# A change to a kernel

A Trainium2 kernel in Tile. Each change is traced through the code before it is run; then its result is given, and at the end why.

## The kernel

This version passes the check below. Parts that the changes do not touch are left out, as marked.

~~~python
import itertools
import math
from contextlib import ExitStack
import numpy as np
import concourse.bass as bass
import concourse.tile as tile
from concourse import mybir
from concourse._compat import with_exitstack
F32 = mybir.dt.float32
F16 = mybir.dt.float16
BF16 = mybir.dt.bfloat16
F32R = mybir.dt.float32r
I32 = mybir.dt.int32
AF = mybir.ActivationFunctionType
ALU = mybir.AluOpType
AX = mybir.AxisListType
PSUM = bass.MemoryType.PSUM
P = 128
C = 128
V = 3 * C
R_CUT = 1.4415
N_RBF = 20
EPS = 1e-05
MAGIC = 12582912.0
TWO_PI = float(np.nextafter(np.float32(2.0 * math.pi), np.float32(0.0)))
NORM = 0.5 * math.sqrt(2.0 / R_CUT)
FEAT = 32
BIAS_ROWS = 65
CARRY = 4
CHUNK = 512
TPC = CHUNK // P
# ... lines 32 to 37 stand in the diff
KEPT = P - 2 * MARGIN
LOW = 256
PARTS = 5
PACK = 4096.0
REC = 8
GROUP = 4
LEAD = 3
LAG = 2
def by_component(ap):
    return ap.rearrange("p (k c) -> p k c", k=3)
class Shared:
    pass
@with_exitstack
def gnn_resnorm(
    ctx: ExitStack,
    tc: tile.TileContext,
    x: bass.AP,
    src: bass.AP,
    dst: bass.AP,
    edge_attr: bass.AP,
    edge_weight: bass.AP,
    w1: bass.AP,
    b1: bass.AP,
    w2: bass.AP,
    b2: bass.AP,
    w3: bass.AP,
# ... lines 64 to 71 left out
):
    nc = tc.nc
    n_nodes, width = x.shape
    n_edges = src.shape[0]
    NB = -(-n_nodes // P)
    tail = n_nodes - (NB - 1) * P
    NCH = -(-n_edges // CHUNK)
    NGR = -(-NCH // CPG)
    NCP = NGR * CPG
    sh = Shared()
    sh.x, sh.src, sh.dst, sh.edge_attr, sh.edge_weight, sh.out = (
        x, src, dst, edge_attr, edge_weight, out,
    )
    sh.n_nodes, sh.width, sh.n_edges, sh.NB, sh.tail = n_nodes, width, n_edges, NB, tail
    sh.NCH, sh.NGR, sh.NCP = NCH, NGR, NCP
    const = ctx.enter_context(tc.tile_pool(name="const", bufs=1))
    fields = ctx.enter_context(tc.tile_pool(name="fields", bufs=1))
    sh.counts = fields.tile([P, NB, NGR * GSPAN + REACH - GSPAN], F16, name="counts")
    edges = sh.counts.rearrange("s a n -> s (a n)")[:NCP, : 10 * CHUNK].bitcast(F32)
    sh.att_r, sh.src_r, sh.wgt_r = (
        edges[:, a * CHUNK : (a + n) * CHUNK] for a, n in ((0, 3), (3, 1), (4, 1))
    )
# ... lines 94 to 97 left out
    full = n_edges // CHUNK
    rest = n_edges - full * CHUNK
    def load_edges(t, ap, per=1):
        flat = ap if per == 1 else ap.rearrange("e k -> (e k)")
        n = full * CHUNK * per
        nc.sync.dma_start(t[:full, :], flat[:n].rearrange("(c e) -> c e", e=CHUNK * per))
        if rest:
            nc.sync.dma_start(
                t[full : full + 1, : rest * per], flat[n:].rearrange("(o e) -> o e", o=1)
# ... lines 107 to 109 left out
    unfilled = full // 32 * 32
    nc.vector.memset(sh.att_r[unfilled:, :], 0.0)
    def numbers(shape, pattern, base, step, name):
        t = const.tile(shape, F32, name=name)
        nc.gpsimd.iota(
            t, pattern=pattern, base=base, channel_multiplier=step,
# ... lines 116 to 119 left out
    assert all(0 <= inside - (SHARE * c - MARGIN) < WIN for c in range(full, NCP))
# ... lines 121 to 123 left out
    first_last = slice(0, 3, 2)
    three = bias_f.rearrange("(r q) f -> r q f", q=32)[:, 0, :]
    nc.sync.dma_start(three[:, :V], b3.rearrange("(o f) -> o f", o=1).to_broadcast([3, V]))
    for h in range(2):
        nc.sync.dma_start(
            three[:, V + h * C : V + (h + 1) * C],
            bu2.rearrange("(h o c) -> h o c", o=1, c=C)[2 * h].to_broadcast([3, C]),
        )
    sh.nodes = const.tile([P, NB * width], F32, name="nodes")
    sh.xt = sh.nodes.rearrange("p (b f) -> p b f", f=width)
    size = CPG * (V + 2 * C)
    sh.more = const.tile([P, 3 * size], F32, name="more")
    sh.rooms = [
        t[:, k * size : (k + 1) * size].rearrange("p (t f) -> p t f", t=CPG)
        for t, n in ((sh.more, 3), (sh.nodes, 2)) for k in range(n)
    ]
    last = n_nodes + MARGIN - (NB - 1) * P
    warm = const.tile([P, 1], F32, name="warm")
    nc.vector.memset(warm, 0.0)
    nc.vector.memset(sh.xt[last // 32 * 32 :, NB - 1, :], 0.0)
# ... lines 144 to 149 left out
    load_all_nodes(nc.scalar, slice(V, width))
# ... lines 151 to 158 left out
    load_all_nodes(nc.gpsimd, slice(0, V))
    def load(engine, ap, shape, name):
        t = const.tile(shape, F32, name=name)
        engine.dma_start(t, ap)
        return t
    sh.h_t = const.tile([C, NB * P], F32, name="h_t")
    sh.w1_sb = load(nc.sync, w1, [C, C], "w1_sb")
    sh.b1_sb = load(nc.sync, b1.rearrange("(p o) -> p o", o=1), [C, 1], "b1_sb")
    sh.w3_sb = load(nc.sync, w3, [C, V], "w3_sb")
# ... lines 168 to 170 left out
    w2_sb = const.tile([P, V + CARRY], F32)
    nc.vector.memset(w2_sb, 0.0)
    for i in range(GROUP):
        nc.gpsimd.dma_start(w2_sb[i * FEAT : i * FEAT + N_RBF, :V], w2)
        nc.gpsimd.dma_start(
            w2_sb[i * FEAT + N_RBF : i * FEAT + N_RBF + 1, :V], b2.rearrange("(o f) -> o f", o=1)
        )
    sh.w2_sb = w2_sb
    sh.u_sb = load(nc.gpsimd, u, [C, C], "u_sb")
    sh.v_sb = load(nc.gpsimd, v, [C, C], "v_sb")
    sh.wu1_sb = load(nc.gpsimd, wu1.rearrange("(h p) f -> p h f", p=C), [C, 2, C], "wu1_sb")
    sh.bu1_sb = load(nc.gpsimd, bu1.rearrange("(p o) -> p o", o=1), [C, 1], "bu1_sb")
    sh.wu2_sb = load(
        nc.gpsimd, wu2.rearrange("p (h c) -> p h c", c=C)[:, first_last, :], [C, 2, C], "wu2_sb"
    )
    sh.b3, sh.bu2 = b3, bu2
# ... lines 187 to 194 left out
    sh.ones_r = const.tile([BIAS_ROWS, P], BF16, name="ones_r")
    nc.vector.tensor_copy(sh.ones_r, ones[:BIAS_ROWS, :])
    nc.vector.tensor_scalar(half_n, half_n, 0.5, None, op0=ALU.mult)
    sh.ones, sh.ident, sh.lane, sh.part, sh.half_n = ones, ident, lane, part, half_n
    row_i = front.tile([P, 1], I32)
    nc.vector.tensor_copy(row_i, part)
    nc.vector.tensor_scalar(row_i, row_i, -WIN, None, op0=ALU.bitwise_and)
# ... lines 202 to 207 left out
    nc.vector.tensor_scalar(w2_sb[:, V:], lane[:, :CARRY], own, None, op0=ALU.is_equal)
    nc.vector.scalar_tensor_tensor(
        place[:, 0:1], place[:, 2:3], float(SHARE - WIN) / WIN, part, op0=ALU.mult, op1=ALU.add
# ... lines 211 to 217 left out
    sh.sel = const.tile([P, 2, P], F32, name="sel")
# ... lines 219 to 226 left out
    nc.vector.tensor_scalar(ends[:, 1:2], ends[:, 1:2], float(WIN - 1), None, op0=ALU.is_gt)
# ... lines 228 to 234 left out
    sh.carried = fields.tile([P, NGR, TPC * CPG, CARRY], F32, name="carried")
    sh.attr, sh.local = sh.carried[:, :, :, :3], sh.carried[:, :, :, 3]
    sh.weight = fields.tile([P, NGR, TPC * CPG], F32, name="weight")
    sh.src_i = fields.tile([P, NGR, TPC * CPG], I32, name="src_i")
    sh.src_f = fields.tile([P, NGR, TPC * CPG], F32, name="src_f")
    def by_tile(ps, t, col, per, to, bufs=2):
# ... lines 241 to 244 left out
        nc.scalar.copy(
            to.rearrange("p g (i j) -> p i g j", i=TPC),
            tp[:, :, :NCP].rearrange("p i (g j) -> p i g j", j=CPG),
# ... lines 248 to 253 left out
        s_t = front.tile([C, 4 * P], F32, name="s_t", bufs=3)
        nc.vector.tensor_copy(s_t[:, : n * P], tp[:, : n * P])
        s_ts.append(s_t)
    def inner_layer(s_t, b0, n):
        hp = ps_front.tile([C, 4 * P], F32, name="pp", bufs=4)
        nc.tensor.matmul(hp[:, : n * P], sh.w1_sb, s_t[:, : n * P], start=True, stop=True)
        nc.scalar.activation(
            sh.h_t[:, b0 * P : (b0 + n) * P], hp[:, : n * P], AF.Silu, bias=sh.b1_sb
        )
    sh.by_tile = by_tile
    by_tile(ps_front, local_r, 0, 1, sh.local, 1)
    sh.table1 = tc.dram_tile([NB * P, V + 2 * C], F32, name="table1")
    sh.table2 = tc.dram_tile([NB * P, width], F32, name="table2")
    def make_rows(b0, n):
        row = sh.rooms[b0 // 4]
        for b in range(b0, b0 + n):
            pp = ps_front.tile([P, 4 * P], F32, name="pp", bufs=4)[:, :V]
            nc.tensor.matmul(pp, sh.ones_r, sh.bias[:, :V], start=True, stop=False)
            nc.tensor.matmul(
                pp, sh.h_t[:, b * P : (b + 1) * P], sh.w3_sb, start=False, stop=True
            )
            table_row(nc, sh, pp, b, row[:, b - b0, :])
    def make_sources(step):
        if step == 0:
            nc.vector.tensor_scalar(
                sh.src_r, sh.src_r.bitcast(I32), float(MARGIN), None, op0=ALU.add
# ... lines 280 to 285 stand in the diff
        turn_s(*span)
    inner_layer(s_ts[0], *spans[0])
    sh.bias = const.tile([BIAS_ROWS, V + 2 * C], BF16, name="bias")
    def split_bias(cols):
        left = bias_f[:BIAS_ROWS, cols]
        nc.vector.tensor_copy(sh.bias[:, cols], left)
        nc.vector.tensor_sub(left, left, sh.bias[:, cols])
        for row in range(32, BIAS_ROWS, 32):
            nc.vector.tensor_copy(sh.bias[row : row + 1, cols], bias_f[row : row + 1, cols])
        low_row = slice(BIAS_ROWS - 1, BIAS_ROWS)
        nc.vector.tensor_sub(
            sh.bias[low_row, cols], bias_f[low_row, cols], sh.bias[low_row, cols]
        )
    split_bias(slice(0, V))
    inner_layer(s_ts[1], *spans[1])
    turn_s(*spans[2])
    assert len(spans) == 3
    make_rows(*spans[0])
    make_sources(0)
    inner_layer(s_ts[2], *spans[2])
    make_rows(*spans[1])
    make_sources(1)
    make_rows(*spans[2])
    split_bias(slice(V, V + 2 * C))
    front_scope.close()
    misses_v = nc.values_load(missed_i[0:1, 0:1], min_val=0, max_val=n_edges)
# ... lines 312 to 318 left out
def by_sixteen(n):
    whole = n // 16 * 16
    return [(first, end) for first, end in ((0, whole), (whole, n)) if end > first]
def load_nodes(engine, sh, to, first, end, cols, at=0):
    low, high, node = places(sh, first)
    if end > first + 1:
        n = P * (end - first)
        engine.dma_start(
            to[:, first - at : end - at, cols],
# ... lines 328 to 330 left out
    for i, j in by_sixteen(high - low):
        engine.dma_start(to[low + i : low + j, first - at, cols], sh.x[node + i : node + j, cols])
def turns(nc, rbf, r, half_n, n):
# ... lines 334 to 336 left out
    nc.vector.tensor_mul(
        turn[:, :, :N_RBF],
        ratio[:, :, None].to_broadcast([P, n, N_RBF]),
        half_n[:, None, :].to_broadcast([P, n, N_RBF]),
# ... lines 341 to 350 left out
def damp(nc, rbf, r, wave, basis, n):
# ... lines 352 to 357 left out
    nc.vector.tensor_mul(
        basis[:, :, :N_RBF],
        wave[:, :, :N_RBF],
        cut[:, :, None].to_broadcast([P, n, N_RBF]),
    )
def second_table(tc, sh):
    nc = tc.nc
    NB, width, x1, ident = sh.NB, sh.width, sh.x1, sh.ident
    with tc.tile_pool(name="upd1", bufs=1) as one, tc.tile_pool(
        name="upd2", bufs=1
    ) as two, tc.tile_pool(name="ps_upd", bufs=1, space=PSUM) as ps_upd:
# ... lines 369 to 403 left out
        for b in range(NB):
# ... lines 405 to 421 left out
            nc.vector.tensor_mul(
                row[:, :V].rearrange("p (c k) -> p c k", k=3),
                vu[:, b, :].rearrange("p (c k) -> p c k", k=3),
                s13[:, 0, :, None].to_broadcast([P, C, 3]),
# ... lines 426 to 449 left out
def first_table(tc, sh):
    nc = tc.nc
    NB = sh.NB
    with tc.tile_pool(name="node1", bufs=1) as one, tc.tile_pool(
        name="node2", bufs=2
    ) as two, tc.tile_pool(name="ps_node", bufs=2, space=PSUM) as ps_node:
        s_t = one.tile([C, NB * P], F32)
        h_t = one.tile([C, NB * P], F32)
        for b0 in range(0, NB, 4):
            n = min(4, NB - b0)
            cols = slice(b0 * P, (b0 + n) * P)
# ... lines 461 to 469 left out
            nc.tensor.matmul(pp, sh.ones_r, sh.bias[:, :V], start=True, stop=False)
            nc.tensor.matmul(pp, h_t[:, b * P : (b + 1) * P], sh.w3_sb, start=False, stop=True)
            table_row(nc, sh, pp, b, two.tile([P, V + 2 * C], F32, name="row"))
def table_row(nc, sh, pp, b, row):
    nc.scalar.copy(row[:, V:], pp[:, C:])
    nc.vector.tensor_mul(
        row[:, :V].rearrange("p (k c) -> p k c", k=3),
        sh.xt[:, b, :V].rearrange("p (c k) -> p k c", k=3),
        pp[:, None, :C].to_broadcast([P, 3, C]),
    )
    nc.sync.dma_start(sh.table1[b * P : (b + 1) * P, :], row)
def windowed(tc, sh):
    nc = tc.nc
    NB, NGR, NCH, width = sh.NB, sh.NGR, sh.NCH, sh.width
    lane, ident = sh.lane, sh.ident
    last_rows = sh.n_edges - (NCH - 1) * CHUNK
    NP = NB * P
    BANK = 512
    EPG = TPC * CPG
    CASTS = 2
    assert NP == PARTS * LOW and P == 2 * GSPAN and WIN == 2 * SHARE and NGR == 2 * NB
    assert NB * width == 2 * CPG * (V + 2 * C)
    assert LOW == 2 * P and PARTS * REACH <= BANK and sh.n_nodes + MARGIN <= NP
    def lanes(g, i, j):
        c = g * CPG + j
# ... lines 495 to 501 stand in the diff
        return [j for j in range(CPG) if lanes(g, i, j)]
    def runs(g, i):
        out = []
        for j in tiles(g, i):
            if out and lanes(g, i, out[-1][-1]) == lanes(g, i, j):
                out[-1].append(j)
# ... lines 508 to 513 stand in the diff
        return max(i for i in range(TPC) if lanes(g, i, j))
    resid = tc.dram_tile([NP, width], F32, name="resid")
    spilled = tc.dram_tile([(NB + 2) * P, width], F32, name="spilled")
    counts = sh.counts
    by_group = counts.rearrange("s (p h) n -> s h p n", h=2)
    with tc.tile_pool(name="msg", bufs=4) as pool, tc.tile_pool(
        name="rbf", bufs=1
    ) as rbf, tc.manual_schedule(), ExitStack() as banks:
        number = pool.tile([P, LOW], F16, name="number", bufs=1)
        nc.gpsimd.iota(
            number, pattern=[[1, LOW]], base=0, channel_multiplier=0,
            allow_small_or_imprecise_dtypes=True,
        )
        turn = pool.tile([P, 2, N_RBF, EPG], F32, name="turn", bufs=1)
        upper, lower = (
            pool.tile([P, NB, width], F32R, name=name, bufs=1) for name in ("upper", "lower")
        )
        NE = NGR * EPG
        every = sh.weight.rearrange("p g t -> p (g t)")
        inv = pool.tile([P, V], F32, name="vv", bufs=1)[:, :NE]
        ratio = pool.tile([P, NE], F32, name="ratio", bufs=1)
        quarter = pool.tile([P, 1], F32, name="quarter", bufs=1)
        eps = pool.tile([P, 1], F32, name="eps", bufs=1)
        fade = pool.tile([P, NE], F32, name="fade", bufs=1)
        src_f = sh.src_f.rearrange("p g t -> p (g t)")
        low = pool.tile([P, NE], F32, name="low", bufs=1)
# ... lines 540 to 561 left out
        def split_sources(step):
            if step == 0:
                floors(part, LOW)
                nc.vector.scalar_tensor_tensor(
                    column, part[:, :, None].to_broadcast([P, NE, 2]), float(WIN),
                    sh.local.rearrange("p g t -> p (g t)")[:, :, None].to_broadcast([P, NE, 2]),
# ... lines 568 to 581 left out
        sums = {1: pool.tile([P, width], F32, name="sums_1", bufs=2)}
        nc.gpsimd.memset(sums[1][P - WIN :, :], 0.0)
        def work():
            return ps_work.tile([P, BANK], F32, name="work")
        rows_of, msgs, onehots, turned, hots, spread = {}, {}, {}, {}, {}, {}
# ... lines 587 to 589 left out
        def gather(t, behind=None):
            g, i = batches[t]
            rows_t = next(rooms)
            for j in tiles(g, i):
                n = lanes(g, i, j)
                got = nc.gpsimd.indirect_dma_start(
                    out=rows_t[:n, j, :],
                    out_offset=None,
                    in_=sh.table1,
                    in_offset=bass.IndirectOffsetOnAxis(
                        ap=sh.src_i[:n, g, i * CPG + j : i * CPG + j + 1], axis=0
                    ),
                )
                if behind is not None and j == 0:
                    tc.add_manual_dep(
                        got.ins, behind.ins.name, sync,
                        reason="so that rows come while PE is ahead of DVE",
                    )
            rows_of[t] = rows_t
        def make_turns(g, n, part):
            shape = [P, n, N_RBF, EPG]
            args = turn[:, :n].rearrange("p g n t -> p (g n t)")
            if part == 0:
                share = ratio[:, g * EPG : (g + n) * EPG].rearrange("p (g t) -> p g t", t=EPG)
                nc.vector.tensor_mul(
                    turn[:, :n], share[:, :, None, :].to_broadcast(shape),
                    sh.half_n[:, None, :, None].to_broadcast(shape),
# ... lines 617 to 625 left out
                nc.scalar.activation(args, args, AF.Sin, scale=TWO_PI)
        wholes = {}
        basis = pool.tile([P, EPG, FEAT], F32, name="basis", bufs=1)
        nc.gpsimd.memset(basis[:, :, N_RBF:], 0.0)
        nc.gpsimd.memset(basis[:, :, N_RBF], 1.0)
        def make_basis(g):
            nc.vector.tensor_mul(
                basis[:, :, :N_RBF],
                turn[:, (g + 1) % 2 if g else 0].rearrange("p n t -> p t n"),
                fade[:, g * EPG : (g + 1) * EPG, None].to_broadcast([P, EPG, N_RBF]),
            )
        def carry(g):
            nc.scalar.copy(basis[:, :, N_RBF + 1 : N_RBF + 1 + CARRY], sh.carried[:, g])
        def turn_basis(g):
            tp = work()
            for i in range(TPC):
                nc.tensor.transpose(
                    tp[:, i * P : (i + 1) * P],
                    basis[:, i * CPG : (i + 1) * CPG, :].rearrange("p t f -> p (t f)"), ident,
                )
            turned[g] = pool.tile([P, TPC, P], F32, name="basis_t", bufs=2)
            nc.scalar.copy(turned[g].rearrange("p i e -> p (i e)"), tp)
        def make_hot(t):
            hots[t] = pool.tile([P, CPG, WIN], F32, name="hot", bufs=2)
            for js, n, m in runs(*batches[t]):
                shape = [m, n, WIN]
# ... lines 652 to 658 stand in the diff
            spread[t] = pool.tile([P, CPG, 3, WIN], F32, name="spread", bufs=2)
            for js, n, m in runs(*batches[t]):
                shape = [m, n, 3, WIN]
# ... lines 662 to 668 stand in the diff
            onehots[t] = pool.tile([P, CPG, P], F16, name="one", bufs=3)
            for j in tiles(g, i):
                e = g * EPG + i * CPG + j
                nc.scalar.activation(
                    onehots[t][:, j, :], number[:, :P], AF.Abs, bias=low[:, e : e + 1]
                )
        def mark_sources(t):
            g, i = batches[t]
            for j in tiles(g, i):
                e = g * EPG + i * CPG + j
                one = onehots[t][:, j, :]
                nc.scalar.activation(
                    one, one, AF.Relu, scale=less[:, e : e + 1], bias=worth[:, e : e + 1]
                )
        def edge_factors(t):
            g, i = batches[t]
# ... lines 685 to 691 stand in the diff
        def messages(t):
            g, i = batches[t]
# ... lines 694 to 707 stand in the diff
            g, i = batches[t]
            pair = pool.tile([P, CPG, PARTS * WIN], F16, name="pair", bufs=2)
            for js, n, m in runs(g, i):
                e = g * EPG + i * CPG + js.start
                shape = [m, n, PARTS * WIN // 2, 2]
                nc.vector.tensor_tensor(
                    pair[:m, js, :].rearrange("p t (l h) -> p t l h", h=2),
                    number[:m, : PARTS * WIN].rearrange("p (l h) -> p l h", h=2)[
                        :, None
                    ].to_broadcast(shape),
                    column[:m, e : e + n, None, :].to_broadcast(shape),
                    op=ALU.is_equal,
                )
            pairs[t] = pair
        def add_messages(t):
            g, i = batches[t]
            if i == 0:
                aggs[g] = ps_sum.tile([P, width], F32, name="agg")
            agg, msg, js = aggs[g], msgs.pop(t), tiles(g, i)
            for j in js:
                m = lanes(g, i, j)
                nc.tensor.matmul(
                    agg[j * WIN : (j + 1) * WIN, :], hots[t][:m, j, :],
                    msg[:m, j, :width], start=(i == 0), stop=False, skip_group_check=True,
                )
            for c in range(3):
                for j in js:
                    m = lanes(g, i, j)
                    nc.tensor.matmul(
                        agg[j * WIN : (j + 1) * WIN, c * C : (c + 1) * C],
                        spread[t][:m, j, c, :], msg[:m, j, width:],
                        start=False, stop=(i == last_tile(g, j) and c == 2),
                        skip_group_check=True,
                    )
        def count_links(t):
            g, i = batches[t]
            if i == 0:
                adjs[g] = ps_sum.tile([P, BANK], F32, name="adj")
            adj, one, pair, js = adjs[g], onehots.pop(t), pairs.pop(t), tiles(g, i)
            to = adj[:, : PARTS * REACH].rearrange("s (p n) -> s p n", n=REACH)
            for j in js:
                m = lanes(g, i, j)
                at = j * SHARE
                nc.tensor.matmul(
                    to[:, :, at : at + WIN], one[:m, j, :],
                    pair[:m, j, :].rearrange("e (p n) -> e p n", n=WIN),
                    start=(i == 0 and j == js[0]), stop=(i == last_tile(g, j)),
                    skip_group_check=True,
                )
        def close_group(g):
            agg, rows = aggs.pop(g), group_rows(g)
            if g % 2 == 0:
                assert rows == P
# ... lines 761 to 769 stand in the diff
            high = pool.tile([P, PARTS, REACH], F32, name="high", bufs=1)[:, :, : reach(g)]
            nc.scalar.activation(high, adj, AF.Identity, scale=1.0 / PACK, bias=magic[:, 0:1])
            both = pool.tile([P, 2, PARTS, REACH], F16, name="both", bufs=1)[:, :, :, : reach(g)]
            nc.scalar.activation(both[:, 1], high, AF.Identity, bias=magic[:, 1:2])
            boths[g] = both
            if g % 2 and g + 2 < NGR:
# ... lines 776 to 781 stand in the diff
                both[:, 0], both[:, 1], -PACK, links(g), op0=ALU.mult, op1=ALU.add
            )
            del adjs[g]
        def keep_counts(g):
            both = boths.pop(g)
            new = REACH - GSPAN if g else 0
            nc.vector.tensor_copy(
                by_group[:, :, :, g * GSPAN + new : g * GSPAN + reach(g)], both[:, :, :, new:]
            )
            if g:
                to = by_group[:, :, :, g * GSPAN : (g + 1) * GSPAN - (2 * GSPAN - REACH)]
                nc.vector.tensor_add(to, to, both[:, :, :, : REACH - GSPAN])
        boths = {}
        def reach(g):
            return tiles(g, 0)[-1] * SHARE + WIN
        def links(g):
            return adjs[g][:, : PARTS * REACH].rearrange("s (p n) -> s p n", n=REACH)[:, :, : reach(g)]
        x1s = {}
        blks = {}
        def sum_block(b, k):
            if k == 0:
                blks[b] = (
                    work() if b < NB - 1 else ps_sum.tile([P, BANK], F32, name="begun")
                )
            nc.tensor.matmul(
                blks[b], sh.sel[:, k, :], sums.pop(2 * b + k), start=(k == 0), stop=(k == 1)
            )
        node_x = pool.tile([P, width], F32, name="node_x", bufs=1)
        nc.gpsimd.memset(node_x, 0.0)
# ... lines 811 to 817 stand in the diff
            x1 = pool.tile([P, width], F32, name="x1", bufs=2)
            nc.vector.tensor_add(
                x1[:, :V].rearrange("p (c k) -> p k c", k=3),
                xb[:, :V].rearrange("p (c k) -> p k c", k=3),
                by_component(blk[:, :V]),
            )
            nc.vector.tensor_add(x1[:, V:], xb[:, V:], blk[:, V:])
            x1s[b] = x1
        def keep_rest(b):
            both = sh.h_t[:, :width]
            nc.vector.tensor_add(both, x1s[b], node_x)
            nc.sync.dma_start(resid[b * P : (b + 1) * P, :], both)
        upd = {}
        by_vector = NB - 2, NB - 1
        def turn_nodes(b):
            tp = work()
            for i in range(4):
                nc.tensor.transpose(
                    tp[:, i * P : (i + 1) * P], x1s[b][:, i * C : (i + 1) * C], ident
                )
            x_t = pool.tile([P, 4, P], F32, name="x_t", bufs=1)
            nc.scalar.copy(x_t.rearrange("p i n -> p (i n)"), tp)
            upd[b] = [x_t]
        def times_u(b):
            (x_t,) = upd[b]
            vu_p = work()
# ... lines 844 to 850 left out
        def times_uv(b):
# ... lines 852 to 862 left out
        def over_parts(out, flat, first):
            parts = flat.rearrange("p (c k) -> p k c", k=3)
            for k in range(3):
                lhs, rhs = (parts[:, k, :], ident) if first else (ident, parts[:, k, :])
# ... lines 867 to 874 left out
        def lengths(b):
# ... lines 876 to 882 left out
        def root(b):
# ... lines 884 to 887 left out
        def hidden(b):
# ... lines 889 to 893 left out
        def curve(b):
# ... lines 895 to 902 left out
        def factors(b):
# ... lines 904 to 911 left out
        def scale_row(b):
            vu, vv, h_t, s1 = upd[b]
            row = x1s[b][:, :V]
            nc.vector.tensor_mul(
                row.rearrange("p (c k) -> p c k", k=3),
                vu.rearrange("p (c k) -> p c k", k=3),
                s1[:, :, None].to_broadcast([P, C, 3]),
            )
        def dot_row(b):
# ... lines 921 to 940 left out
        def part_row(b, k):
            cols = slice(0, width if b < NB - 1 else V)
# ... lines 943 to 947 left out
        accs, rest = {}, {}
        ACCS = 1 + 2 + CPG
        def accumulator(b):
# ... lines 951 to 958 left out
            return eb[:, b - 3, :]
# ... lines 960 to 970 left out
        def load_rest(first):
# ... lines 972 to 974 left out
            for k in range(n):
                b = first + k
                rest[b] = to[:, k, :]
        def add_begun(bs):
            for b in bs:
                for part in partial.pop(b):
                    nc.gpsimd.tensor_add(rest[b], rest[b], part)
        casts = {}
        def cast_counts(copy, name, bufs, size, blocks):
            to = pool.tile([P, size, P], F32R, name=name, bufs=bufs)
            n = 0
            for begin, end, b, wide in blocks:
                m = (end - begin) * wide
                view = counts[:, begin:end, b * P : (b + wide) * P]
                if wide > 1:
                    assert end == begin + 1
                    view = view.rearrange("s a (b n) -> s (a b) n", n=P)
                copy(to[:, n : n + m, :], view)
                for k in range(m):
                    casts[(begin, b + k) if wide > 1 else (begin + k, b)] = to[:, n + k, :]
                n += m
        def products(acc, b, first, end, start, stop):
            for a in range(first, end):
                for k, rows in enumerate((upper, lower)):
                    nc.tensor.matmul(
                        acc, casts[a, b], rows[:, a, :],
                        start=(start and a == first and k == 0),
                        stop=(stop and a == end - 1 and k == 1),
                    )
        begun, partial = {}, {}
        def begin_out(chain, a):
            b, begin, end = chain
            if a == begin:
                accs[b] = ps_sum.tile([P, BANK], F32, name="begun")
            products(accs[b], b, a, a + 1, a == begin, a == end - 1)
            if a == end - 1:
# ... lines 1011 to 1014 left out
        def add_out(b, first, end):
# ... lines 1016 to 1018 left out
            products(accs[b], b, first, end, new, end == NB)
        ending = {}
        def end_out(b):
            row = rest.pop(b)
# ... lines 1023 to 1027 left out
            scale = pool.tile([P, 2], F32, name="scale")
            nc.scalar.activation(scale[:, 0:1], moments[:, 1:2], AF.Sqrt, bias=eps)
            nc.scalar.activation(scale[:, 1:2], moments[:, 0:1], AF.Identity, scale=-1.0)
            ending[b] = row, scale, moments[:, 0:1]
        def norm_out(b, engine=None):
            row, scale, mean = ending.pop(b)
            nc.vector.reciprocal(scale[:, 0:1], scale[:, 0:1])
            if engine is None:
                nc.scalar.activation(scale[:, 1:2], scale[:, 1:2], AF.Identity, scale=scale[:, 0:1])
                nc.scalar.activation(
                    row, row, AF.Identity, scale=scale[:, 0:1], bias=scale[:, 1:2]
                )
            else:
                engine.tensor_scalar(
                    row, row, mean, scale[:, 0:1], op0=ALU.subtract, op1=ALU.mult
                )
            low, high, node = places(sh, b)
            for i, j in by_sixteen(high - low):
                nc.sync.dma_start(sh.out[node + i : node + j, :], row[low + i : low + j, :])
        last_step = {}
        for t, (g, _) in enumerate(batches):
            last_step[g] = t
        first, early, late, dve = {}, {}, {}, {}
        def at(when, step, rank, fn, *args):
            when.setdefault(step, []).append((rank, fn, args))
        for g in range(NGR):
# ... lines 1054 to 1060 stand in the diff
                at(early, t, 5, mark_sources, t + 1)
        for g in range(1, NGR, 2):
            base, n = 4 * g - 4, min(2, NGR - g)
            at(dve, max(0, base - 3), 4, make_turns, g, n, 0)
            at(dve, max(0, base - 2), 5, make_turns, g, n, 1)
            at(dve, base - 1 if base else 1, 6, make_turns, g, n, 2)
            at(dve, base + 1, 7, make_turns, g, n, 3)
            at(dve, base + 2, 5, make_basis, g)
            at(early, base + 2, 7, carry, g)
            at(first, base + 3, 1, turn_basis, g)
            if n > 1:
                at(dve, base + 3, 4, make_basis, g + 1)
                at(early, base + 3, 7, carry, g + 1)
                at(early, base + 5, 1, turn_basis, g + 1)
        begins, ends = [], {}
        for b in range(NB):
            begin = last_step[2 * b + 1] + 1
            begins.append(begin)
            if b < NB - 1:
                assert begin == 8 * b + 8
                at(late, begin, 1, sum_block, b, 0)
                at(first, begin + 1, 1, sum_block, b, 1)
                links_at = (
                    (dve, 1, 1, take_block), (dve, 4, 3, keep_rest), (early, 3, 6, turn_nodes),
                    (early, 4, 1, times_u), (late, 4, 1, times_uv), (late, 5, 1, lengths),
                    (first, 6, 3, root), (late, 6, 1, hidden), (first, 7, 1, curve),
                    (late, 7, 1, factors), (dve, 8, 1, scale_row),
# ... lines 1088 to 1095 stand in the diff
                    (early, 2, 1, times_u), (late, 2, 1, times_uv), (late, 3, 1, lengths),
                    (first, 4, 3, root), (early, 4, 1, hidden), (first, 5, 1, curve),
                    (early, 5, 1, factors), (dve, 6, 1, scale_row),
                    (dve, 6, 1, dot_row),
# ... lines 1100 to 1106 stand in the diff
                at(when, begin + step, rank, fn, b)
            when, step, rank = last
# ... lines 1109 to 1115 stand in the diff
                parts = ((dve, end, 9),) * 2 if b < NB - 1 else ((dve, end - 1, 2),)
            for k, (when, step, rank) in enumerate(parts):
                at(when, step, rank, part_row, b, k)
        chains = (
            (0, 0, 3), (1, 0, 3), (2, 0, 3), (3, 0, 4), (4, 0, 4), (5, 0, 5),
            (0, 3, 5), (1, 3, 5), (6, 0, 6), (2, 3, 6), (7, 0, 7), (3, 4, 7),
        )
        row_order = sorted(chains)
        for b, _, end in row_order:
            begun[b] = end
        units = [(chain, a) for chain in chains for a in range(*chain[1:])]
        slots = (
            (0, early), (1, late), (2, late), (3, late), (4, early),
            (4, late), (5, late), (6, late), (7, early), (7, late),
        )
        after = 0
        free_slots = [(8 * c + step, when) for c in range(4, NB) for step, when in slots]
        for chain, a in units:
            ready = max(ends[a] + 4, last_step[2 * chain[0] + 1] + 4, after)
            while free_slots[0][0] < ready:
                free_slots.pop(0)
            step, when = free_slots.pop(0)
            if a == chain[1]:
                block = (a, chain[2], chain[0], 1)
                at(dve, step - 1, 9, cast_counts, nc.scalar.copy, "cast", CASTS, NB - 1, [block])
            at(when, step, 8, begin_out, chain, a)
            after = step + 1 if a == chain[2] - 1 else step
        free = last_step[NGR - 1] + 2
        at(dve, NT - 3, 8, load_rest, 0)
        for k, first_row in enumerate(range(0, len(chains), 5)):
            at(dve, NT - 2 + k, 8, load_begun, first_row)
        at(dve, NT + 1, 8, load_rest, 5)
        for step, bs in ((NT, (0, 1)), (NT + 1, (2, 3, 4)), (NT + 4, (5, 6, 7))):
            at(dve, step, 10, add_begun, bs)
# ... lines 1150 to 1154 left out
        spare = [(when, step) for step in range(free, ends[NB - 1] + 1) for when in (first, early, late)]
        for n, (b, a) in enumerate(units):
            when, step = spare[n * len(spare) // len(units)]
            at(when, step, 7, add_out, b, a, a + 1)
        copy = nc.gpsimd.tensor_copy
        at(
            dve, NT + 2, 8, cast_counts, copy, "cast_last", 1, NB + 2,
            [(old, NB, 0, NB), (begun[ACCS], old, ACCS, 1)],
        )
        for step, bs in (
            (NT - 2, (4, 5)), (NT - 2, (6, 3, 0)), (NT + 2, (1, 2)), (NT + 3, (ACCS + 1,)),
            (NT + 5, (old,)),
        ):
            blocks = [(begun.get(b, 0), old, b, 1) for b in bs]
            at(dve, step, 9, cast_counts, copy, "cast", CASTS, NB - 1, blocks)
        def run(when, step):
            for _, fn, args in sorted(when.get(step, []), key=lambda task: task[0]):
# ... lines 1172 to 1177 left out
        uv_sb = pool.tile([C, C], F32, name="uv", bufs=1)
        with tc.tile_pool(name="ps_rows", bufs=1, space=PSUM) as ps_rows:
            turn_weights()
            ratios()
            cosines()
            for k in range(3):
                make_turns(0, 1, k)
                turn_attr(k)
            make_turns(0, 1, 3)
            fades(0)
            fades(1)
            make_basis(0)
            carry(0)
            split_sources(0)
            split_sources(1)
            ut_p = ps_rows.tile([C, C], F32, name="ut")
            nc.tensor.transpose(ut_p, sh.u_sb, ident)
            ut = pool.tile([C, P], F32, name="n_t", bufs=1)
            nc.scalar.copy(ut, ut_p)
            uv_p = ps_rows.tile([C, C], F32, name="uv_p")
            nc.tensor.matmul(uv_p, ut, sh.v_sb, start=True, stop=True)
            nc.scalar.copy(uv_sb, uv_p)
        ps_work = banks.enter_context(tc.tile_pool(name="ps_work", bufs=1, space=PSUM))
        ps_sum = banks.enter_context(tc.tile_pool(name="ps_sum", bufs=1, space=PSUM))
        eb = ps_work.tile([P, CPG, BANK], F32, name="eb")
        turn_basis(0)
# ... lines 1204 to 1209 stand in the diff
        for t in range(max(*first, *early, *late, *dve) + 1):
            if t < NT:
                messages(t)
            run(first, t)
            if 1 <= t <= NT:
# ... lines 1215 to 1224 stand in the diff
        for b in (0, 4, 5, 6, 3, 1):
            add_out(b, old, NB)
        order = (0, 4, 5, 6, 3, 1, 2, ACCS, ACCS + 1, old)
        end_out(0)
        for b in order[6:9]:
            add_out(b, begun.get(b, 0), NB)
        for k in range(1, NB):
            if k > 1:
                norm_out(order[k - 2])
            if k == NB - 1:
                norm_out(order[k - 1])
            end_out(order[k])
            if order[k] == 1:
                add_out(old, 0, NB)
        norm_out(order[-1], nc.vector)
def general(tc, sh):
    with ExitStack() as ctx:
        _general(ctx, tc, sh)
def _general(ctx, tc, sh):
    nc = tc.nc
    n_edges, width, NB = sh.n_edges, sh.width, sh.NB
    lane, ident = sh.lane, sh.ident
    nc.vector.memset(sh.xt[:, NB - 1, :], 0.0)
    nc.scalar.dma_start(
        sh.xt[:, : NB - 1, :], sh.x[: (NB - 1) * P, :].rearrange("(b p) f -> p b f", p=P)
# ... lines 1250 to 1254 left out
    NG = n_edges // (GROUP * P) + NB
    NT = NG * GROUP
    edges = ctx.enter_context(tc.tile_pool(name="edges", bufs=1))
    sh.bu2_sb = edges.tile([P, 2, C], F32, name="bu2_sb")
    for h, first in ((0, 0), (1, 2 * C)):
# ... lines 1260 to 1276 left out
    assert EJ <= sh.NGR * TPC * CPG
    weight_e = sh.weight.rearrange("p g t -> p (g t)")[:EP, :EJ]
    nc.sync.dma_start(weight_e, sh.edge_weight.rearrange("(p j) -> p j", p=EP))
    before = edges.tile([P, P], F32)
    diff = sort_pool.tile([P, P], I32)
    nc.gpsimd.iota(diff, pattern=[[1, P]], base=0, channel_multiplier=-1)
    nc.vector.tensor_scalar(before, diff, 0.0, None, op0=ALU.is_gt)
# ... lines 1284 to 1292 left out
    records = tc.dram_tile([P * NT, REC], F32, name="records")
    sums1 = tc.dram_tile([NG * P, width], F32, name="sums1")
    sums2 = tc.dram_tile([NG * P, width], F32, name="sums2")
    slots = edges.tile([P, NT, REC], F32)
# ... lines 1297 to 1299 left out
    nc.sync.dma_start(records.rearrange("(p t) f -> p t f", t=NT), slots)
# ... lines 1301 to 1310 left out
    assert EJ <= width
# ... lines 1312 to 1321 left out
    end = edges.tile([P, NB], F32)
    first = sort_pool.tile([EP, NB], F32)
    with tc.tile_pool(name="ps_sort", bufs=1, space=PSUM) as ps_sort:
# ... lines 1325 to 1335 left out
        nc.vector.tensor_tensor_scan(end, ones[:, :NB], groups, 0.0, op0=ALU.mult, op1=ALU.add)
        nc.vector.tensor_sub(start, end, groups)
# ... lines 1338 to 1346 left out
    slot = sort_pool.tile([EP, EJ], F32)
# ... lines 1348 to 1355 left out
    nc.vector.scalar_tensor_tensor(row_i, lane_i, float(NT), tile_i, op0=ALU.mult, op1=ALU.add)
# ... lines 1357 to 1374 left out
    nc.vector.tensor_scalar(last_f, end, -1.0, float(P), op0=ALU.add, op1=ALU.mult)
    last_i = edges.tile([P, NB], I32)
    nc.vector.tensor_scalar(last_i, last_f, sh.part, None, op0=ALU.add)
    sort_scope.close()
    got = nc.sync.dma_start(slots, records.rearrange("(p t) f -> p t f", t=NT))
# ... lines 1380 to 1382 left out
    src_i = edges.tile([P, NT], I32)
    nc.vector.tensor_copy(src_i, slots[:, :, 5])
    basis = edges.tile([P, NT, FEAT], F32)
# ... lines 1386 to 1388 left out
    TQ = NT // NQ
    with tc.tile_pool(name="rbf", bufs=2) as rbf:
        for q in range(NQ):
            ts = slice(q * TQ, (q + 1) * TQ)
            wave = waves(nc, rbf, turns(nc, rbf, slots[:, ts, 3], sh.half_n, TQ), TQ)
            damp(nc, rbf, slots[:, ts, 3], wave, basis[:, ts, :], TQ)
    def edge_sums(table, sums, begin, finish, add, pool, ps_agg):
        wide = table.shape[1]
        hots, aggs = {}, {}
        running = [zeros]
        def close_group(g):
# ... lines 1400 to 1403 left out
            nc.sync.dma_start(sums[g * P : (g + 1) * P, :], total_g)
            running[0] = total_g
        for step in range(NT + LAG):
            t = step
            if t < NT:
# ... lines 1409 to 1415 left out
                begin(t, rows_t)
                hots[t] = pool.tile([P, P], F32, name="hot", bufs=4)
                nc.vector.tensor_scalar(hots[t], lane, slots[:, t, 4:5], None, op0=ALU.is_equal)
            t = step - LAG
# ... lines 1420 to 1429 left out
        for b in range(NB):
            block = pool.tile([P, width], F32, name="block", bufs=4)
            nc.gpsimd.indirect_dma_start(
                out=block,
                out_offset=None,
                in_=sums,
# ... lines 1436 to 1438 left out
    with tc.tile_pool(name="msg", bufs=4) as pool, tc.tile_pool(
# ... lines 1440 to 1442 left out
    ) as ps_bt, tc.manual_schedule():
# ... lines 1444 to 1451 left out
        def edge_factors(t):
            g, i = divmod(t, GROUP)
            if i == 0 and g + 1 < NG:
                turn_basis(g + 1)
            ebs[t] = ps_eb.tile([P, V], F32, name="eb")
            rows = slice(i * FEAT, i * FEAT + N_RBF + 1)
            nc.tensor.matmul(
                ebs[t], basis_t[g][rows, :], sh.w2_sb[rows, :V], start=True, stop=True
            )
        def begin1(t, rows_t):
            if t + LEAD < NT:
                edge_factors(t + LEAD)
            eb = ebs.pop(t)
            msg = pool.tile([P, V + 2 * C], F32, name="msg")
            nc.vector.tensor_mul(msg[:, V:], rows_t[:, V:], eb[:, C:])
            along = pool.tile([P, V], F32, name="along")
            for k in range(3):
                nc.scalar.activation(
                    along[:, k * C : (k + 1) * C], msg[:, V + C :], AF.Copy,
                    scale=slots[:, t, k : k + 1],
                )
            nc.vector.tensor_mul(
                by_component(msg[:, :V]),
                by_component(rows_t[:, :V]),
                eb[:, None, :C].to_broadcast([P, 3, C]),
            )
            msgs[t] = msg, along
        def finish1(t):
            msg, along = msgs.pop(t)
            nc.vector.tensor_add(msg[:, :V], msg[:, :V], along)
            return msg[:, : V + C]
# ... lines 1483 to 1490 left out
        for t in range(LEAD):
            edge_factors(t)
# ... lines 1493 to 1512 left out
def kernel(**inputs):
# ... lines 1514 to 1517 left out
    for name in _INS:
        a = np.ascontiguousarray(inputs[name])
        arrays[f"in_{name}_dram"] = a
        args.append(
            nc.dram_tensor(
                f"in_{name}_dram", a.shape, mybir.dt.from_np(a.dtype), kind="ExternalInput"
            ).ap()
        )
    for i, (shape, dtype) in enumerate(_OUTS):
        args.append(
            nc.dram_tensor(
                f"out_{i}_dram", shape, mybir.dt.from_np(np.dtype(dtype)), kind="ExternalOutput"
# ... lines 1530 to 1535 left out
~~~

## The check

Each version is built for the chip and then run in the instruction-level simulator with its race detector on. The run must end, and the outputs must be finite and agree with the reference within bounds. A version can fail by a data race, a semaphore race, a deadlock, NaN or inf, wrong values, a read of memory that it has not written, or a refusal by the build. The simulator fills memory that was never written with NaN and refuses most reads of bytes that still belong to an earlier tile. Tile gives a tile its slot at its first write; tiles of one tag take their slots in the order in which the code first writes them, while other ready work may be reordered; a deadlock over slots is found when the kernel is built.

## Change 1, to the kernel above

~~~diff
--- before.py
+++ after.py
@@ -32,6 +32,7 @@
 CPG = 4
 SHARE = 16
 MARGIN = 8
+NOWHERE = -1000.0
 WIN = SHARE + 2 * MARGIN
 GSPAN = CPG * SHARE
 REACH = GSPAN - SHARE + WIN
@@ -280,6 +281,11 @@
             )
             return
         by_tile(ps_front, sh.src_r, 0, 1, sh.src_f, 1)
+        if rest % P:
+            c, i = full, rest // P
+            nc.vector.memset(
+                sh.local[rest % P :, c // CPG, i * CPG + c % CPG : i * CPG + c % CPG + 1], NOWHERE
+            )
         nc.vector.tensor_copy(sh.src_i, sh.src_f)
     spans = [(b0, min(4, NB - b0)) for b0 in range(0, NB, 4)]
     for span in spans[:-1]:
@@ -495,7 +501,7 @@
         if c >= NCH:
             return 0
         n = CHUNK if c < NCH - 1 else last_rows
-        return max(0, min(P, n - i * P))
+        return P if n > i * P else 0
     batches = [(g, i) for g in range(NGR) for i in range(TPC) if lanes(g, i, 0)]
     NT = len(batches)
     def tiles(g, i):
@@ -508,6 +514,10 @@
             else:
                 out.append([j])
         return [(slice(js[0], js[-1] + 1), len(js), lanes(g, i, js[0])) for js in out]
+    def room_of(t):
+        g, i = batches[t]
+        first = CPG // 2 if i and i % 2 == 0 and len(tiles(g, i)) <= CPG // 2 else 0
+        return lambda js: slice(js.start + first, js.stop + first)
     def group_rows(g):
         return max(j + 1 for j in range(CPG) if lanes(g, 0, j)) * WIN
     def last_tile(g, j):
@@ -652,7 +662,7 @@
                 nc.vector.tensor_tensor(
                     hots[t][:m, js, :],
                     lane[:m, None, :WIN].to_broadcast(shape),
-                    eb[:m, js, V + 3 : V + 4].to_broadcast(shape),
+                    eb[:m, room_of(t)(js), V + 3 : V + 4].to_broadcast(shape),
                     op=ALU.is_equal,
                 )
         def make_spread(t):
@@ -662,7 +672,7 @@
                 nc.vector.tensor_mul(
                     spread[t][:m, js],
                     hots[t][:m, js, None, :].to_broadcast(shape),
-                    eb[:m, js, V : V + 3, None].to_broadcast(shape),
+                    eb[:m, room_of(t)(js), V : V + 3, None].to_broadcast(shape),
                 )
         def distances(t):
             g, i = batches[t]
@@ -685,7 +695,8 @@
             for j in tiles(g, i):
                 rows = slice(j * FEAT, j * FEAT + N_RBF + 1 + CARRY)
                 made = nc.tensor.matmul(
-                    eb[:, j, : V + CARRY], turned[g][rows, i, :], sh.w2_sb[rows, :],
+                    eb[:, room_of(t)(slice(j, j + 1)).start, : V + CARRY],
+                    turned[g][rows, i, :], sh.w2_sb[rows, :],
                     start=True, stop=True,
                 )
             return made
@@ -694,14 +705,16 @@
             msg = rows_of.pop(t)
             make_hot(t)
             for js, n, m in runs(g, i):
-                nc.vector.tensor_mul(msg[:m, js, V:], msg[:m, js, V:], eb[:m, js, C:V])
+                nc.vector.tensor_mul(
+                    msg[:m, js, V:], msg[:m, js, V:], eb[:m, room_of(t)(js), C:V]
+                )
             make_pair(t)
             make_spread(t)
             for js, n, m in runs(g, i):
                 nc.vector.tensor_mul(
                     msg[:m, js, :V].rearrange("p t (k c) -> p t k c", k=3),
                     msg[:m, js, :V].rearrange("p t (k c) -> p t k c", k=3),
-                    eb[:m, js, None, :C].to_broadcast([m, n, 3, C]),
+                    eb[:m, room_of(t)(js), None, :C].to_broadcast([m, n, 3, C]),
                 )
             msgs[t] = msg
         def make_pair(t):
@@ -761,9 +774,6 @@
                 sums[g] = pool.tile([P, width], F32, name="sums_0", bufs=1)
                 nc.scalar.copy(sums[g], agg)
             else:
-                if rows < KEPT:
-                    assert rows == P - WIN
-                    nc.vector.memset(sums[g][rows:KEPT, :], 0.0)
                 own = min(rows, KEPT)
                 nc.scalar.copy(sums[g][:own, :], agg[:own, :])
             adj = links(g)
@@ -776,6 +786,11 @@
                 assert rows == P
                 sums[g + 2] = pool.tile([P, width], F32, name="sums_1", bufs=2)
                 nc.scalar.copy(sums[g + 2][P - WIN :, :], agg[P - WIN :, :])
+        def clear_rest(g):
+            rows = group_rows(g)
+            if rows < KEPT:
+                assert rows == P - WIN
+                nc.gpsimd.memset(sums[g][rows:KEPT, :], 0.0)
         def low_counts(g):
             both = boths[g]
             nc.vector.scalar_tensor_tensor(
@@ -811,7 +826,7 @@
         def fetch_nodes(b):
             if b == NB - 1:
                 rows = sh.n_nodes + MARGIN - b * P
-                nc.vector.memset(node_x[rows // 32 * 32 :, :], 0.0)
+                nc.gpsimd.memset(node_x[rows // 32 * 32 :, :], 0.0)
             load_nodes(nc.sync, sh, node_x[:, None, :], b, b + 1, slice(0, width), b)
         def take_block(b):
             blk, xb = blks.pop(b), node_x
@@ -1054,7 +1069,8 @@
             end = last_step[g] + 1
             at(early, end, 0, close_group, g)
             at(dve, end, 5, low_counts, g)
-            at(dve, end + (2 if g % 2 else 3), 3, keep_counts, g)
+            at(dve, NT if g == NGR - 2 else end + (2 if g % 2 else 3), 9, keep_counts, g)
+        at(dve, NT - 3, 1, clear_rest, NGR - 1)
         for t in range(NT):
             if t + 1 < NT:
                 at(first, t, 9, distances, t + 1)
@@ -1088,8 +1104,16 @@
                     (dve, 9 if begin + 10 < NT else 8, 3, dot_row),
                 )
                 last = (early, 10, 6)
+                if b == NB - 2:
+                    links_at = (
+                        (dve, 1, 1, take_block), (dve, 2, 3, keep_rest), (late, 2, 6, turn_nodes),
+                        (early, 3, 1, times_u), (late, 3, 1, times_uv), (late, 4, 1, lengths),
+                        (first, 5, 3, root), (late, 5, 1, hidden), (first, 6, 1, curve),
+                        (late, 6, 1, factors), (dve, 7, 1, scale_row), (dve, 7, 3, dot_row),
+                    )
+                    last = (first, 8, 1)
             else:
-                at(late, begin - 2, 9, sum_block, b, 0)
+                at(early, begin, 1, sum_block, b, 0)
                 at(late, begin, 1, sum_block, b, 1)
                 links_at = (
                     (dve, 0, 3, take_block), (dve, 1, 2, keep_rest), (early, 1, 6, turn_nodes),
@@ -1100,7 +1124,7 @@
                 )
                 last = (first, 7, 1)
             if b in by_vector:
-                for step in (4, 8) if b < NB - 1 else (2, 6):
+                for step in (3, 7) if b < NB - 1 else (2, 6):
                     at(dve, begin + step, 4, add_parts, b)
             at(dve, begin - 3, 9, fetch_nodes, b)
             for when, step, rank, fn in links_at:
@@ -1109,7 +1133,7 @@
             if begin + step < NT:
                 ends[b] = end = begin + step
                 at(when, end, rank, end_row, b)
-                parts = (first, end + 1, 2), (dve, end + 3, 2)
+                parts = (first, end + 1, 2), (dve, NT - 2 if b == NB - 3 else end + 3, 2)
             else:
                 ends[b] = end = begin + min(step, 9)
                 at(first, end, 1, end_row, b)
@@ -1204,6 +1228,12 @@
         distances(0)
         mark_sources(0)
         ahead = 3
+        twos = [t for t in range(NT) if len(tiles(*batches[t])) <= CPG // 2]
+        assert twos == [NT - 3, NT - 2, NT - 1]
+        def soon(t):
+            if t < twos[0] - 1:
+                return t + 1, t + 2
+            return (t + 2 if t > twos[0] - 1 else t + 1), min(t + 3, NT)
         for t in range(min(ahead, NT)):
             gather(t)
         edge_factors(0)
@@ -1215,10 +1245,10 @@
                 add_messages(t - 1)
                 count_links(t - 1)
             run(early, t)
-            if t + 1 < NT:
-                made = edge_factors(t + 1)
+            for t1 in range(*soon(t)):
+                made = edge_factors(t1)
             if t + ahead < NT:
-                gather(t + ahead, made)
+                gather(t + ahead, made if t + ahead < NT - 3 else None)
             run(late, t)
             run(dve, t)
         assert NB == ACCS + 3
~~~

### Trace

1. The hunks in order:
- `NOWHERE` is a new constant.
- `make_sources` gains a VectorE memset of part of `sh.local`.
- `lanes` returns P for a partial tile.
- `room_of` is new, and `make_hot`, `make_spread`, `edge_factors` and `messages` index the banks of `eb` through it.
- The memset in `close_group` moves to `clear_rest` on GpSimd. The `node_x` memset also moves to GpSimd.
- `keep_counts` goes from rank 3 to rank 9, and group NGR-2 moves to step NT.
- `clear_rest` is placed at NT-3.
- Block NB-2 gets an earlier chain of steps. `sum_block(NB-1, 0)` moves from late NT-2 to early NT. `add_parts` and one `part_row` move.
- `soon` makes edge factors ahead for the last three batches, and the last three gathers lose their manual dependency.

2. Sizes. `NP == PARTS * LOW` gives 1280, so NB = 10 and NGR = 20. `twos == [NT - 3, NT - 2, NT - 1]` together with `group_rows` means that group 19 has three chunks, the last of which fits in one tile. So NCH = 79, full = 78, every group has four batches and NT = 80. `last_step[18]` = 75 and `last_step[19]` = 79.

3. Can padded lanes now spoil the sums? With c = 78 and i = 0 the memset covers `sh.local[rest % P :, 19, 2:3]`, the same column that `i * CPG + j` names for group 19, tile 0, j = 2. It follows the `by_tile` that fills `sh.local`. The value travels through `carried`, basis, transpose and `w2_sb` as -1000, so `is_equal` with lanes 0..31 gives 0 and `hots` and `spread` are zero there. `column` is formed from part * 32 and local, which stays negative, so `pair` is zero too. The pad fills of source and weight are in left-out lines. The printed assertion on `inside` covers chunks from `full` onwards. The value of `rest`, and so the start partition of the memset, is not printed.

4. Do the `eb` rooms overlap? Batch 76 has three tiles in rooms 0..2. Batches 77 and 79 use rooms 0 and 1, and batch 78 (i = 2) uses rooms 2 and 3. `soon(75)` gives 76. `soon(76)` gives 77 and 78, issued after `messages(76)` has read its rooms. `soon(77)` gives 79, after `messages(77)`. `soon(78)` and `soon(79)` give empty ranges. Each batch is made once, and each room is read before it is overwritten. `turned[19]` is made by `turn_basis(19)` in first at 75, before its use for batch 76. Each room is one 512-word bank, so PE and VectorE work in different banks or are ordered.

5. Is `clear_rest(19)` placed between the right writes? `close_group(17)` at early 72 creates `sums[19]` and writes rows 96..127. The memset at dve 77 zeroes rows 96..111. `close_group(19)` at early 80 copies rows 0..95. `sum_block(9, 1)` reads at late 80. `sums[18]` is made at early 76 and read at early 80, after rank 0. The rows agree with the old code.

6. Does `keep_counts` still meet its tile? `close_group(g)` contains `both = pool.tile([P, 2, PARTS, REACH], F16, name="both", bufs=1)`, so there is a single slot. For g = 18 it is written at early 76, completed by `low_counts(18)` at dve 76, and last read by `keep_counts(18)`. The old step was 76 + 3 = 79, before `close_group(19)` at early 80. For a middle group such as g = 10, end = 44: the reader is at 47 and the next writer at 48, so it is safe. For odd g = 17, the reader is at 74 and the next writer at 76.

7. The new step for g = 18 is dve NT = 80. In step 80 the loop runs `run(early, 80)` first. `close_group(19)` allocates the next `both`, and its first write is `nc.scalar.activation(both[:, 1], high, ...)`. That write needs the only slot, which is free only after the two VectorE instructions of `keep_counts(18)`.

8. Could those two instructions get ahead? Step 80 of `dve` is sorted by rank: `low_counts(19)` has rank 5 and `keep_counts(18)` rank 9. `low_counts(19)` writes `both[:, 0]` from `both[:, 1]` of the new tile. The body stands under `tc.manual_schedule()`, and the code orders its steps itself. In that order VectorE holds `low_counts(19)` in front of `keep_counts(18)`. The Trainium skill page "PSUM — Partial Sum Buffer" states that the VectorE queue is strict FIFO. The cycle is: ScalarE's write of new `both` waits for the release by `keep_counts(18)`, which stands behind `low_counts(19)`, which waits for ScalarE's write. No second slot breaks it.

9. A second place is touched by the rank. `keep_counts(19)` runs at dve 80 + 2 = 82 with rank 9. The `cast_last` call is at dve NT + 2 = 82 with rank 8 and block `(old, NB, 0, NB)`. Its assertion `end == begin + 1` makes old = 9, so it reads `counts[:, 9:10, 0:1280]`. Group 18 fills columns 1152..1247 and `reach(19)` = 64, so columns 1248..1279 come only from `keep_counts(19)`. With old rank 3 that write came first; now the read does. The `edges` alias covers only flat f16 elements below 5120, while this range begins at 9 * 1296 + 1248 = 12912. No printed line writes it earlier, so this would be a read of unwritten memory if the run got that far.

10. Remaining places. `fetch_nodes(9)` at dve 77 follows `keep_rest(8)`, now at dve 74, so `node_x` has been read. `blks[9]` moves from late 78 to early 80 in tag `begun`, whose chain units the passing schedule finished before 78; `take_block(9)` reads it at dve 80. The last gathers lose only a pacing edge, and their rooms still carry tracked accesses. The tags of the earlier block-8 chain are partly in left-out lines.

11. Weighing. The slot cycle on `both` follows from one buffer, program order and ranks, and is met while the kernel is built, before any simulated read. The early read of `counts` is certain too but comes only at run time, and would surface first if the builder moved `keep_counts(18)` ahead. The forecast is a deadlock over the slot of `both`, with the unwritten read as the alternative.

Verdict before the run: it deadlocks (chance of passing: 4 in 100).

### Result

The version deadlocked.

~~~text
DeadlockException: Deadlock detected!
Tile both_5724 (needed by I-5725, InstActivation from kernel.py::783) is waiting for a slot of tag 'both' (without tag= or offset=, a tile's tag is its name) of pool 'msg' (bufs=1); all of that tag's slots are held by both_5585.
If the tiles on a line above must be live at the same time, raise bufs= for their tag or give some of them another tag.
  line 1562, in kernel: with tile.TileContext(nc) as tc:
~~~

## Why change 1 failed

Another version passed the same check. Against the failing version:

~~~diff
--- before.py
+++ after.py
@@ -1069,7 +1069,9 @@
             end = last_step[g] + 1
             at(early, end, 0, close_group, g)
             at(dve, end, 5, low_counts, g)
-            at(dve, NT if g == NGR - 2 else end + (2 if g % 2 else 3), 9, keep_counts, g)
+            at(
+                dve, end + (2 if g % 2 else 3), 9 if g == NGR - 2 else 3, keep_counts, g
+            )
         at(dve, NT - 3, 1, clear_rest, NGR - 1)
         for t in range(NT):
             if t + 1 < NT:
~~~

`close_group` takes `both` with `bufs=1`, so group 19 can write its tile only after the last reader of group 18's tile, `keep_counts(18)`. The change schedules that reader with `NT if g == NGR - 2`, at step 80 of `dve`. `last_step[19]` is 79, so `close_group(19)` runs in `early` of the same step 80, ahead of `dve`.

Its `nc.scalar.activation(both[:, 1], high, ...)` therefore waits for a slot. `low_counts(19)` (rank 5) reads that result and stands on VectorE before the two instructions of `keep_counts(18)` (rank 9), which alone end the old tile's use. Under `tc.manual_schedule()` the written order holds, so the cycle cannot open.

The message names the tag, `bufs=1`, the waiting tile both_5724 for I-5725 and the holder both_5585. That these are groups 19 and 18 is likely, since every other group keeps its reader ahead of the next writer.

The repair's `end + (2 if g % 2 else 3)` returns `keep_counts(18)` to step 79, before the next first write. This cures the cycle. The rule, one slot per `bufs` and a slot taken at first write, comes from the check's description and the message. The repair's rank expression also returns every other group to rank 3, which is a separate matter.

On a chip. The build stops while the instructions are being ordered, so no program exists and nothing reaches a chip.

The trace in hindsight. The forecast was right. Steps 6 to 8 decided it: one slot, reader at step 80 behind `low_counts(19)`, writer in `early` of step 80.

Step 9 is false in "Group 18 fills columns 1152..1247" and "columns 1248..1279 come only from". REACH is 80, so group 18 fills 1152..1231, and 1232..1279 come only from `keep_counts(19)`. The flat start in step 9, `9 * 1296 + 1248 = 12912`, is wrong for the same reason: it is 9 * 1296 + 1232 = 12896, still far above 5120. Its conclusion stands in the printed code: rank 9 puts that write after the rank 8 `cast_last` read at step 82. Not run. The passing version does not have it, since group 19 is back at rank 3.

Step 3 rested on left-out lines for `column`, and step 10 on an unworked chain schedule. The repair leaves both places alone and passes, which settles them for the check.

To carry over. When a task that last reads a `bufs=1` tile is moved to a later step under a manual schedule, compare its step and rank with the next first write of that tag and with every task that depends on that write on the same engine. When its rank changes for all groups, also check the same-step readers of what it writes.
